# A change to a kernel

A Trainium2 kernel in Tile. Each change is traced through the code before it is run; then its result is given, and at the end why.

## The inputs

From the reference program:

~~~python
kernel_name = 'mk_conv_preact_d4_conv_nchw64_d0df46'
~~~

The reference program's inputs, by name, type and shape:

~~~text
x: float32 [4, 64, 256, 256]
L0_conv_w_in: float32 [384, 64]
L0_conv_w_dw: float32 [384, 1, 3, 3]
L0_conv_fft_filter: float32 [384, 1, 1, 8, 5]
L0_conv_w_out: float32 [64, 192]
L1_conv_kernel: float32 [64, 64, 3, 3]
L2_conv_core: float32 [64, 64, 1, 1]
L2_conv_periphery: float32 [8]
L2_conv_threshold: float32 [1]
L2_conv_scale: float32 [1]
L3_conv_weights1: float32 [64, 64, 16, 16, 2]
L3_conv_weights2: float32 [64, 64, 16, 16, 2]
~~~

## The kernel

This version passes the check below. Parts that the changes do not touch are left out, as marked.

~~~python
from contextlib import ExitStack
from itertools import count
import numpy as np
import concourse.bass as bass
import concourse.tile as tile
from concourse import mybir
from concourse._compat import with_exitstack
F32 = mybir.dt.float32
U32 = mybir.dt.uint32
AF = mybir.ActivationFunctionType
ALU = mybir.AluOpType
PSUM = bass.MemoryType.PSUM
DRAM = bass.MemoryType.DRAM
C = 64
HID = 192
PATCH = 8
MODES = 16
GROUPS = 32
EPS = 1e-5
def _patch_kernel():
    p = PATCH
    h, w = np.meshgrid(np.arange(p), np.arange(p), indexing="ij")
    rows, pick = [], []
# ... lines 24 to 63 left out
    half = np.arange(128) // C
# ... lines 65 to 98 left out
class _Net:
    def __init__(self, ctx, tc, a):
        self.tc, self.nc, self.a = tc, tc.nc, a
        self.B, _, self.H, self.W = a["x"].shape
        nc = self.nc
        cp = self.cp = ctx.enter_context(tc.tile_pool(name="const", bufs=1))
        self.sp = ctx.enter_context(tc.tile_pool(name="stat", bufs=2))
        dp = ctx.enter_context(tc.tile_pool(name="scratch", bufs=1, space=DRAM))
        self.xs = [
            [dp.tile([C, self.H, self.W], F32, tag=f"x{n}_{b}", name=f"x{n}_{b}") for b in range(self.B)]
# ... lines 109 to 114 left out
        self.mhalf = cp.tile([128, 1], F32, name="mhalf")
        nc.vector.memset(self.mhalf, -0.5)
        self.r = [cp.tile([128, self.B], F32, name=f"r{n}") for n in range(4)]
        self.nb = [cp.tile([128, self.B], F32, name=f"nb{n}") for n in range(4)]
    def load(self, name, pool=None):
        src = self.a[name]
        t = (pool or self.cp).tile(list(src.shape), F32, name=f"sb_{name}")
        self.nc.sync.dma_start(t, src)
        return t
    def after(self, dma, ins):
        why = mybir.DependencyInfo(mybir.DependencyClass.Sync, mybir.DependencyReason.DATA)
        self.tc.add_manual_dep(dma.ins, ins.ins.name, why, reason="pace")
    def slot(self, k, name):
        return self.slots.tile([128, 11, self.W + 2], F32, tag=f"y{k}", name=name)
    def next_norms(self):
        for parts in list(self.norms):
            if next(parts, self) is self:
                self.norms.remove(parts)
    def stats_tile(self, name, n):
        return self.sp.tile([128, self.H // 2, 6], F32, tag="bst", name=name)[:, 0:n]
    def group_norm(self, *args):
        for _ in self.group_norm_parts(*args):
            pass
    def sums_parts(self, n, b, acc, c, size):
        nc, sp = self.nc, self.sp
        def aggregate(mv):
            t = sp.tile([128, 2], F32, tag="sums", name=f"sums{n}_{b}")
            nc.vector.tensor_reduce(t, acc.rearrange("p k s -> p s k"), mybir.AxisListType.X, ALU.add)
            nc.vector.tensor_scalar(t, t, 1.0 / size, None, ALU.mult)
            nc.vector.tensor_copy(mv[:, 0:1], t[:, 0:1])
            d = sp.tile([128, 1], F32, tag="sumd", name=f"sumd{n}_{b}")
            nc.vector.tensor_add(d, t[:, 0:1], c)
            nc.vector.tensor_mul(d, d, d)
            nc.vector.tensor_sub(mv[:, 1:2], t[:, 1:2], d)
        return self.group_norm_parts(n, b, aggregate)
    def group_norm_parts(self, n, b, bst, avg=None):
        same, moved = avg or (self.avg, self.avg)
        nc, sp = self.nc, self.sp
        mv = sp.tile([128, 2], F32, tag="mv", name=f"mv{n}_{b}")
# ... lines 154 to 162 left out
        gm = sp.tile([128, 1], F32, tag="gm", name=f"gm{n}_{b}")
        nc.vector.tensor_copy(gm, ps[:, 0:1])
        d = sp.tile([128, 1], F32, tag="gd", name=f"gd{n}_{b}")
        nc.vector.tensor_sub(d, mv[:, 0:1], gm)
        q = sp.tile([128, 1], F32, tag="gq", name=f"gq{n}_{b}")
# ... lines 168 to 173 left out
        v = sp.tile([128, 1], F32, tag="gv", name=f"gvs{n}_{b}")
# ... lines 175 to 178 left out
    def group_norm32_parts(self, n, b, bst):
        nc, sp, avg, sel = self.nc, self.sp, self.avg32, self.sel32
        mv = sp.tile([128, 2, 2], F32, tag="mv2", name=f"mv{n}_{b}")
# ... lines 182 to 186 left out
        rn = sp.tile([128, 2, 2], F32, tag="rn2", name=f"rn{n}_{b}")
        gm = sp.tile([128, 2], F32, tag="gm2", name=f"gm{n}_{b}")
        nc.vector.tensor_copy(gm, ps[:, 0:2])
        d = sp.tile([128, 2], F32, tag="gd2", name=f"gd{n}_{b}")
# ... lines 191 to 196 left out
        v = sp.tile([128, 2], F32, tag="gv2", name=f"gvs{n}_{b}")
# ... lines 198 to 207 left out
    def normalize(self, dst, src, n, b, p0=0, p1=128):
        self.nc.scalar.activation(
            dst, src, AF.Identity, bias=self.nb[n][p0:p1, b : b + 1], scale=self.r[n][p0:p1, b : b + 1]
        )
    def layer0(self, dst):
        with ExitStack() as ctx:
            self._layer0(ctx, dst)
    def _layer0(self, ctx, dst):
        tc, nc, a, B, H, W = self.tc, self.nc, self.a, self.B, self.H, self.W
        pool = lambda name, bufs, **k: ctx.enter_context(tc.tile_pool(name=name, bufs=bufs, **k))
        pp = pool("l0p", 1, space=PSUM)
        turn = count()
        def quad(name):
            return pp.tile([128, 4, 512], F32, tag=f"p{next(turn) % 2}", name=name)
        self.small = lambda name: quad(name)[:, 0, :]
        P = PATCH
        HW2 = W // 2
        NP = H // P
        HC = W // P // 2 + 1
        CW = 2 * HC
        NJ = H // 8
        Q = 32
        NC = 112
        PB = HID // 4
        NR = 11
        L = CW * NR
        NG = PB // 4
        halves = [slice(0, C), slice(C, 128)]
        quarters = [slice(k * Q, (k + 1) * Q) for k in range(4)]
        blocks = [(b, i0) for b in range(B) for i0 in range(-1, NP, NR)]
        NB, NI = len(blocks), len(blocks) // B
        cp = pool("l0c", 1)
        p_xn, p_x, p_st = pool("l0xn", NR + 1), pool("l0x", 2), pool("l0st", 2)
        p_w, p_h = pool("l0w", 4), pool("l0h", 3)
        dr = ctx.enter_context(tc.tile_pool(name="l0d", bufs=1, space=DRAM))
        p_g = ctx.enter_context(tc.tile_pool(name="l0g", bufs=2, space=DRAM))
        wts = [dr.tile([2, 64, 2, Q, NC], F32, name=f"wt{t}") for t in range(HID // C)]
        src_t = a["x"].rearrange("b c (j s r) w -> b c j s r w", r=4, s=2)
        def input_stats(t, k, bst):
            tf = t.rearrange("p r w -> p (r w)")
            n = 4 * W // 512
            for i in range(n):
                nc.vector.bn_stats(bst[:, k * n + i, :], tf[:, i * 512 : (i + 1) * 512])
        new_bst0 = lambda b: self.sp.tile([128, NJ * 4 * W // 512, 6], F32, tag="bst0", name=f"bst0_{b}")
        ctx_a = ExitStack()
        p_a = ctx_a.enter_context(tc.tile_pool(name="l0a", bufs=1))
        p_s = ctx_a.enter_context(tc.tile_pool(name="l0as", bufs=7))
        filt, kext = self.load("filt", p_a), self.load("c_kext", p_a)
        wdw = self.load("w_dw", p_a)
        tab = p_a.tile([128, 6, 5, 225], F32, name="tab")
        kx = p_a.tile([128, 17, 17], F32, name="kx")
        def tables(t):
            ps = self.small(f"kx_{t}")
            nc.tensor.matmul(ps[:, 0:289], filt[:, 128 * t : 128 * (t + 1)], kext, start=True, stop=True)
            nc.vector.tensor_copy(kx.rearrange("p u v -> p (u v)"), ps[:, 0:289])
            at = lambda y, x: kx[:, y : y + 15, x : x + 15]
            for y in range(3):
                w = lambda x: wdw[:, t, 3 * y + x : 3 * y + x + 1]
                o = lambda c: tab[:, y, c].rearrange("p (u v) -> p u v", v=15)
                nc.vector.tensor_scalar(o(0), at(y, 0), w(0), None, ALU.mult)
                nc.vector.tensor_scalar(o(1), at(y, 2), w(2), None, ALU.mult)
                nc.vector.scalar_tensor_tensor(o(2), at(y, 1), w(1), o(0), ALU.mult, ALU.add)
                nc.vector.scalar_tensor_tensor(o(3), at(y, 1), w(1), o(1), ALU.mult, ALU.add)
# ... lines 271 to 275 left out
        ROWS = {"own": {6: 3, 7: 0}, "next": {6: 2, 7: 4}}
        COLS = {"own": {6: 2, 7: 0}, "next": {6: 1, 7: 3}}
# ... lines 278 to 293 left out
        def weights(t, copies):
            for hh in range(2):
                T = p_a.tile([128, 4, 8, NC + Q], F32, tag=f"T{hh}", name=f"T_{t}_{hh}")
# ... lines 297 to 315 left out
        xns, x0, wl, st, gs, bst0s, bst1, loads, rts = ({} for _ in range(9))
        xr = lambda v: v.rearrange("c (i r) w -> r c i w", r=P)
        win = cp.tile([128, 4, 3 * PB], F32, name="win")
        wo1 = cp.tile([128, C], F32, name="wo1")
        wo6 = cp.tile([128, C], F32, name="wo6")
# ... lines 321 to 323 left out
        def load_x(row, p_x=p_x):
            b, i = row
            x0[row] = p_x.tile([128, P, HW2], F32, tag="x", name=f"x0_{b}_{i}")
            for s in range(2):
                nc.sync.dma_start(x0[row][halves[s]], a["x"][b, :, P * i : P * i + P, s * HW2 : (s + 1) * HW2])
        def normalize_x(row):
            b, i = row
            xn = xns[row] = p_xn.tile([128, HW2 // P, P, P], F32, tag="xn", name=f"xn_{b}_{i}")
            self.normalize(
                xn.rearrange("p m r w -> p r m w"), x0.pop(row).rearrange("p r (m w) -> p r m w", w=P), 0, b
            )
        E1, O1, O2, E2 = 0, HC, 1, HC
        def expand(p, kb, t):
            b, i0 = blocks[p]
            ps = quad(f"psu_{p}_{kb}_{t}")
            xn = xns[b, i0 + t]
            for k in range(2):
                for m in range(4):
                    for s in range(2):
                        for odd in range(2):
                            nc.tensor.matmul(
                                ps[halves[1 - odd], 2 * s + k, 2 * PB * m : 2 * PB * (m + 1)],
                                xn[halves[s], 2 * (4 * k + m) + odd].rearrange("p r w -> p (r w)"),
                                win[halves[s], kb, PB * (1 - odd) : PB * (3 - odd)], start=True, stop=True,
                            )
            v = ps[:, :, 0 : 8 * PB].rearrange("p s (m c) -> p c s m", m=4)
            n = 4 * 4
            at = lambda h, o: u[h, :, t * CW + o : t * CW + o + n].rearrange("p c (s m) -> p c s m", s=4)
            first, second = v[:, 0:PB], v[:, PB : 2 * PB]
            nc.scalar.copy(at(slice(0, 128), 1), first)
            lo, hi = halves
            (nc.vector.tensor_copy if t % 2 else nc.scalar.copy)(at(hi, E2 + 1), second[lo])
            nc.vector.tensor_copy(at(lo, O1), second[hi])
        def load_w(j):
            p, k = divmod(j, HID // 8)
            if p >= NB:
                return
            w = wl[j] = p_w.tile([128, 2, 4, NC], F32, tag="w", name=f"w_{j}")
            nc.sync.dma_start(
                w, wts[k // 8][:, :, :, 4 * (k % 8) : 4 * (k % 8) + 4].rearrange("h i k c n -> (h i) k c n")
            )
        UNITS = ((64, 16, 0, 1), (80, 28, 1, 0), (108, 4, 1, 1))
        def cells(h, c, down, right):
            v = u[halves[h], c]
            o, step = (((E1, O1 - E1), (O1, E1 + 1 - O1)), ((E2, O2 - E2), (O2, E2 + 1 - O2)))[h][right]
            return bass.AP(
                tensor=v.tensor, offset=v.offset + down * CW + o, ap=[v.ap[0], [CW, NR], [step, 2], [1, HC]]
            )
        def convolve(p, kb, g):
            ps = quad(f"pc_{p}_{kb}_{g}")
            G = NG * kb + g
            w = wl[p * (HID // 8) + G // 2]
            out = lambda lo, m, k, h: ps[lo : lo + m, 2 * k + h, 0:L].rearrange("p (i x j) -> p i x j", i=NR, x=2)
            for k in range(2):
                for c in range(2):
                    for h in range(2):
                        nc.tensor.matmul(
                            out(C * c, C, k, h), w[halves[h], k, 2 * (G % 2) + c, 0:C], cells(h, 4 * g + 2 * k + c, 0, 0),
                            start=True, stop=False, tile_position=(h * C, c * C), skip_group_check=True,
                        )
            for n, (c0, m, down, right) in enumerate(UNITS):
                for k in range(2):
                    for c in range(2):
                        q = C * c + Q * (1 - k)
                        for h in range(2):
                            nc.tensor.matmul(
                                out(q, m, k, h), w[halves[h], k, 2 * (G % 2) + c, c0 : c0 + m],
                                cells(h, 4 * g + 2 * k + c, down, right),
                                start=False, stop=(n == 2), tile_position=(h * C, q), skip_group_check=True,
                            )
            h = p_h.tile([128, 2, L], F32, tag="h", name=f"h_{p}_{kb}_{g}")
            v = ps.rearrange("p (k h) n -> p h k n", h=2)[:, :, :, 0:L]
            nc.scalar.activation(h, v[:, 0], AF.Gelu)
            nc.vector.tensor_mul(h, h, v[:, 1])
            if p not in gs:
                gs[p] = p_g.tile([2, HID // 2, 2 * Q, L], F32, tag="g", name=f"g_{p}")
            nc.gpsimd.dma_start(gs[p][:, 2 * G : 2 * G + 2].rearrange("k c p l -> (c p) k l"), h)
        def planes(r):
            if r < 5:
                return [(0, 6 * r, 0, 6), (1, 4 + 2 * r, 6, 2)]
            if r == 5:
                return [(0, 30, 0, 2), (1, 28, 2, 4), (1, 14, 6, 2)]
            return [(1, 16 + 6 * (r - 6), 0, 6), (1, 2 * (r - 6), 6, 2)]
        def rows_in(p, r):
            b, i0 = blocks[p]
            lo, hi = (max(0, -i0), NR) if r < P - 1 else (0, min(NR, NP - 1 - i0))
            return lo, hi, i0 + lo + (r == P - 1), (r + 1) % P
        def load_g(p, r, half):
            pools, queues = sources[p == NB - 1], (nc.sync, (nc.sync, nc.scalar)[p == NB - 1])
            g1 = pools[0].tile([128, 4, L], F32, tag="g1", name=f"g1_{p}_{r}_{half}")
            g6 = pools[1].tile([128, 2, L], F32, tag="g6", name=f"g6_{p}_{r}_{half}")
            loads[p, r, half] = g1, g6
            q0 = 4 * half
            for x, p0, q, n in planes(r):
                part = lambda lo, m: (max(q, lo), min(q + n, lo + m))
                for k in range(2):
# ... lines 420 to 423 left out
                    for s in range(2):
                        lo, hi = part(q0 + 2 * s, 2)
                        if lo < hi:
                            queues[k].dma_start(
                                g6[quarters[2 * s + k], lo - q0 - 2 * s : hi - q0 - 2 * s],
                                gs[p][k, C : HID // 2, at + lo : at + hi],
                            )
        def load_r(p, r):
            lo, hi, j0, rr = rows_in(p, r)
            rt = rts[p, r] = sources[p == NB - 1][2].tile([128, NR, HW2], F32, tag="r", name=f"r_{p}_{r}")[:, 0 : hi - lo]
            for s in range(2):
                nc.sync.dma_start(
                    rt[halves[s]], xr(a["x"][blocks[p][0]])[rr][:, j0 : j0 + hi - lo, s * HW2 : (s + 1) * HW2]
                )
        def load_unit(p, r):
            if p < 0 or p >= NB:
                return
            load_r(p, r)
            for half in range(2):
                load_g(p, r, half)
        def project(p, r):
            b, i0 = blocks[p]
            lo, hi, j0, rr = rows_in(p, r)
            m = hi - lo
            po = quad(f"po_{p}_{r}")
            rt = rts.pop((p, r))
            n = m * 16
            def moving(g, q, s):
                d = q < 7
                o, step = (O1 + 8 * s, E1 + 1 - O1) if d else (E1 + 8 * s, O1 - E1)
                return bass.AP(
                    tensor=g.tensor, offset=g.offset + lo * CW + o, ap=[g.ap[0], [CW, m], [1, 8], [step, 2]]
                )
            out = lambda q, s: po[halves[s], q // 2, n * (q % 2) : n * (q % 2 + 1)].rearrange(
                "p (i j x) -> p i j x", i=m, x=2
            )
            for half in range(2):
                g1, g6 = loads.pop((p, r, half))
                for q in range(4 * half, 4 * half + 4):
                    for s in range(2):
                        nc.tensor.matmul(
                            out(q, s), wo1, moving(g1[:, q % 4], q, s), start=(q % 2 == 0), stop=False,
                            skip_group_check=True,
                        )
                for q in (0, 2, 1, 3):
                    for s in range(2):
                        k = q // 2
                        nc.tensor.matmul(
                            out(4 * half + q, s), wo6[halves[k]], moving(g6[halves[k], q % 2], 4 * half + q, s),
                            start=False, stop=True, tile_position=(k * C, s * C), skip_group_check=True,
                        )
            rv = rt.rearrange("p i (j w) -> p w (i j)", w=P)
            pv = po[:, :, 0 : 2 * n].rearrange("p b (k n) -> p b k n", k=2)
            v = rv[:, 1:7].rearrange("p (b k) n -> p b k n", k=2)
            nc.vector.tensor_add(v, v, pv[:, 0:3])
            v = bass.AP(tensor=rv.tensor, offset=rv.offset + 7, ap=[rv.ap[0], [-7, 2], rv.ap[2]])
            nc.vector.tensor_add(v, v, pv[:, 3])
            if b not in bst1:
                bst1[b] = (self.stats_tile(f"bst1_{b}", 72), count())
            bst, slot = bst1[b]
            for k in range(0, m, 4):
                v = rt[:, k : min(k + 4, m)].rearrange("p i w -> p (i w)")
                nc.vector.bn_stats(bst[:, next(slot), :], v)
            if p % NI == NI - 1 and r == P - 1:
                self.norms.append(self.group_norm_parts(1, b, bst))
            for s in range(2):
                nc.gpsimd.dma_start(xr(dst[b])[rr][:, j0 : j0 + m, s * HW2 : (s + 1) * HW2], rt[halves[s]])
        def load_stats(b, j):
            t = st[b, j] = p_st.tile([128, 4, W], F32, tag="st", name=f"st{b}_{j}")
            for s in range(2):
                nc.sync.dma_start(t[halves[s]], src_t[b, :, j, s])
        def next_stats(b, j):
            if b not in bst0s:
                bst0s[b] = new_bst0(b)
            input_stats(st.pop((b, j)), j, bst0s[b])
            if j == NJ - 1:
                self.norms.append(self.group_norm_parts(0, b, bst0s.pop(b)))
        ordered = tc.manual_schedule(
            engines={
# ... lines 503 to 505 left out
        with ordered:
# ... lines 507 to 510 left out
            def first_stats(k):
                if k >= NJ:
                    return
                t = parts[k] = p_s.tile([128, 4, W], F32, tag="x", name=f"st_{k}")
                nc.sync.dma_start(t.rearrange("p r w -> p (r w)"), flat[:, 4 * W * k : 4 * W * (k + 1)])
            for k in range(7):
                first_stats(k)
            copies = [nc.scalar.copy, nc.gpsimd.tensor_copy, nc.scalar.copy]
            for k in range(NJ):
                if k % 10 == 0 and k < 30:
                    tables(k // 10)
                    weights(k // 10, copies)
                input_stats(parts.pop(k), k, bst0)
                first_stats(k + 7)
            rows = rows_of(0)
            for row in rows[:7]:
                load_x(row, p_s)
            for s in range(2):
                nc.sync.dma_start(win[halves[s]], a["w_in"].rearrange("c (k n) -> c k n", k=4))
                nc.sync.dma_start(wo6[halves[s]], a["w_out"][128:HID])
            nc.sync.dma_start(wo1, a["w_out"][0:128])
            for row in rows[7:9]:
                load_x(row)
            for j in range(3):
                load_w(j)
            self.group_norm(0, 0, bst0, avgs)
            for k, row in enumerate(rows):
                normalize_x(row)
                if 7 <= k < 9:
                    load_x(rows[k + 2])
            ctx_a.close()
            p_1, p_6 = (pool(n, 2, side="right") for n in ("l0g1", "l0g6"))
            p_r = pool("l0r", 2, side="right")
            ctx_u = ExitStack()
            u = ctx_u.enter_context(tc.tile_pool(name="l0u", bufs=1))
            u = u.tile([128, PB, (NR + 1) * CW + 2], F32, name="u")
            sources = [[p_1, p_6, p_r]]
            rows_u = u[:, :, 0 : (NR + 1) * CW].rearrange("p c (t w) -> p c t w", w=CW)
            lo, hi = halves
            nc.gpsimd.memset(rows_u[lo, :, :, E1], 0.0)
            nc.gpsimd.memset(rows_u[lo, :, :, O1 + HC - 1], 0.0)
            nc.gpsimd.memset(rows_u[hi, :, :, 0], 0.0)
            nc.gpsimd.memset(rows_u[hi, :, :, E2], 0.0)
            nc.gpsimd.memset(u[:, :, (NR + 1) * CW :], 0.0)
            for p in range(NB + 1):
                units = iter(range(P if p > 0 else 0))
                ahead = 1
                if p == NB:
                    ctx_u.close()
                    sources.append([pool("l0g1e", 6), pool("l0g6e", 6), pool("l0re", 3)])
                    ahead = 3
                for r in range(ahead):
                    load_unit(p - 1, r)
                def unit():
                    r = next(units, None)
                    if r is None:
                        return
                    project(p - 1, r)
                    if r + ahead < P:
                        load_unit(p - 1, r + ahead)
# ... lines 571 to 576 left out
                b, i0 = blocks[p]
                rows = rows_of(p)
                after = rows_of(p + 1) if p + 1 < NB else []
                fresh = [row for row in after if row not in xns]
                for t in (0, NR):
                    if not 0 <= i0 + t < NP:
                        nc.gpsimd.memset(rows_u[:, :, t], 0.0)
                nk = [] if b + 1 >= B else list(range(p % NI * NJ // NI, (p % NI + 1) * NJ // NI))
                loaded = []
                for kb in range(4):
                    for t in range(NR + 1):
                        if 0 <= i0 + t < NP:
                            expand(p, kb, t)
                    unit()
                    for g in range(NG):
                        G = NG * kb + g
                        if g % 2 == 0:
                            load_w(p * (HID // 8) + G // 2 + 3)
                        if kb == 3 and g < 2 and g < len(fresh):
                            load_x(fresh[g])
                        convolve(p, kb, g)
                        self.next_norms()
                        if g == NG // 2:
                            unit()
                        if kb < 3:
                            if g % 3 == 2 and nk:
                                k = nk.pop(0)
                                load_stats(b + 1, k)
                                loaded.append(k)
                            if g % 3 == 1 and loaded:
                                next_stats(b + 1, loaded.pop(0))
                        else:
                            for k in loaded[:1]:
                                next_stats(b + 1, loaded.pop(0))
                            if 0 <= g - 1 < len(fresh):
                                k = g - 1
                                normalize_x(fresh[k])
                                if k + 2 < len(fresh):
                                    load_x(fresh[k + 2])
                for row in rows:
                    if row not in after:
                        xns.pop(row)
    def layer1(self, src, dst):
        with ExitStack() as ctx:
            self._layer1(ctx, src, dst)
    def _layer1(self, ctx, src, dst):
        tc, nc, a, B, H, W = self.tc, self.nc, self.a, self.B, self.H, self.W
        pool = lambda name, bufs, **k: ctx.enter_context(tc.tile_pool(name=name, bufs=bufs, **k))
        cp, p_t = pool("l1c", 1), pool("l1t", 2)
        p_s, p_o, pp = pool("l1s", 2), pool("l1o", 3), pool("l1p", 1, space=PSUM)
        p_i = pool("l1i", 2)
        turn = count()
        def pair(name):
            return pp.tile([128, 2, 512], F32, tag=f"p{next(turn) % 4}", name=name)
        self.small = lambda name: pair(name)[:, 0, :]
        rows2 = lambda t: t.rearrange("p s (r w) -> p s r w", r=2)
        W1 = W + 1
        halves = [slice(0, C), slice(C, 128)]
# ... lines 635 to 638 left out
        NI = len(its)
        xt, ts, ms, sums, outs, acc, folded = ({} for _ in range(7))
        def load(n):
            if n >= NI:
                return
            b, r0 = its[n]
            x = xt[n] = self.slot(n % 2, f"x1_{n}")[:, 0:10, 0:W]
            for s in range(2):
                top = r0 + 8 * s - 1
                i0, i1 = max(0, -top), min(10, H - top)
                nc.sync.dma_start(x[halves[s], i0:i1], src[b][:, top + i0 : top + i1, :])
        for n in range(3):
            load(n)
        wk = cp.tile([128, 3, 3, C], F32, name="wk")
        for s in range(2):
            nc.sync.dma_start(wk[halves[s]], a["k3"])
        gs = [wk[:, 0]] + [cp.tile([128, 3, C], F32, name=f"wg{k}") for k in range(2)] + [wk[:, 2]]
        side = cp.tile([128, 3, C], F32, name="wside")
# ... lines 657 to 660 left out
        half = cp.tile([128, C], F32, name="half")
        for s in range(2):
            nc.vector.tensor_scalar(half[halves[s]], self.ident[halves[s], halves[s]], 0.5, None, ALU.mult)
        junk = cp.tile([128, 2, 4, W], F32, name="junk")
        def fold(b):
            r = self.r[1][:, b : b + 1]
            t = p_i.tile([128, 2], F32, tag="i", name=f"i_{b}")
            nc.vector.reciprocal(t[:, 0:1], r)
            nc.vector.scalar_tensor_tensor(t[:, 1:2], self.nb[1][:, b : b + 1], -1.0, t[:, 0:1], ALU.mult, ALU.mult)
            w = p_i.tile([128, 2, C], F32, tag="w", name=f"wi_{b}")
            nc.vector.scalar_tensor_tensor(w[:, 0], half, t[:, 0:1], gs[1][:, 1], ALU.mult, ALU.add)
            nc.vector.tensor_scalar(w[:, 1], half, t[:, 0:1], None, ALU.mult)
            nc.vector.tensor_sub(w[:, 1], gs[2][:, 1], w[:, 1])
            folded[b] = t[:, 1:2], w
# ... lines 675 to 690 left out
        def transform(n, *which):
# ... lines 692 to 694 left out
            if n not in ts:
                ts[n] = p_t.tile([128, 4, 4, W + 2], F32, tag="t", name=f"t_{n}")
# ... lines 697 to 718 left out
        def fetch(n):
            t = sums[n, 1] = p_s.tile([128, 2, 512], F32, tag="s1", name=f"s1_{n}")
            nc.scalar.activation(t, ms.pop((n, 1)), AF.Identity, bias=folded[its[n][0]][0])
        def middle(n):
            m1, m2 = sums.pop((n, 1)), ms.pop((n, 2))
            for i, op in ((0, nc.vector.tensor_add), (3, nc.vector.tensor_sub)):
                t = sums[n, i] = p_s.tile([128, 2, 512], F32, tag=f"s{i}", name=f"s{i}_{n}")
                op(t, m1, m2)
        def result(n, i):
            if n not in outs:
                outs[n] = p_o.tile([128, 2, 4, W], F32, tag="o", name=f"o1_{n}")
            r = i // 3
            nc.vector.tensor_add(
                outs[n][:, :, r : r + 3 : 2], rows2(ms.pop((n, i))), rows2(sums.pop((n, i)))
            )
        def finish(n):
# ... lines 735 to 739 left out
            if k == 0:
                acc[b] = self.sp.tile([128, H // 16, 2], F32, tag="acc", name=f"acc_{b}")
            nc.scalar.activation(junk, o, AF.Identity, accum_out=acc[b][:, k, 0:1])
            if k == 0:
                acc["c", b] = self.sp.tile([128, 1], F32, tag="accc", name=f"accc_{b}")
# ... lines 745 to 776 left out
    def layer2(self, src, dst):
        with ExitStack() as ctx:
            self._layer2(ctx, src, dst)
    def _layer2(self, ctx, src, dst):
        tc, nc, a, B, H, W = self.tc, self.nc, self.a, self.B, self.H, self.W
        pool = lambda name, bufs, **k: ctx.enter_context(tc.tile_pool(name=name, bufs=bufs, **k))
# ... lines 783 to 786 left out
        def pair(name):
            return pp.tile([128, 2, 512], F32, tag=f"p{next(turn) % 4}", name=name)
        self.small = lambda name: pair(name)[:, 0, :]
        rows2 = lambda t: t.rearrange("p z (r w) -> p z r w", r=2)
        Q = 32
        W1 = W + 1
        halves = [slice(0, C), slice(C, 128)]
        quarters = [slice(k * Q, (k + 1) * Q) for k in range(4)]
        z = p_z.tile([128, 2, 10, W + 2], F32, name="z")
        its = [(b, r0) for b in range(B) for r0 in range(0, H, 32)]
        NI = len(its)
        xt, xn, rt, q, masks, sels, po, bst = ({} for _ in range(8))
        def load(n, g, s, ins=None):
            if n >= NI:
                return
            b, r0 = its[n]
            if s == 0:
                xt[n, g] = self.slot(((2 * n + g) % 3) % 2, f"x2_{n}_{g}")[:, 0:10, 0:W]
            top = r0 + 16 * g + 8 * s - 1
            i0, i1 = max(0, -top), min(10, H - top)
            d = nc.sync.dma_start(xt[n, g][halves[s], i0:i1], src[b][:, top + i0 : top + i1, :])
            if ins:
                self.after(d, ins)
# ... lines 810 to 815 left out
        ones = cp.tile([128, Q], F32, name="ones")
        nc.vector.memset(ones, 1.0)
        peri, thr, scl = self.load("peri", cp), self.load("thr", cp), self.load("scl", cp)
        nthr = cp.tile([128, 1], F32, name="nthr")
        nc.vector.tensor_scalar(nthr, thr, -1.0, None, ALU.mult)
        wc = cp.tile([128, C], F32, name="wc")
        for s in range(2):
            nc.sync.dma_start(wc[halves[s]], a["core"])
        eye = cp.tile([128, Q], F32, name="eye2")
# ... lines 825 to 827 left out
        wp = cp.tile([128, 8, Q], F32, name="wp")
# ... lines 829 to 831 left out
        def outer(t, n, h, j):
            b, r0 = its[n]
            v = t[b].rearrange("(q p) (g x) w -> p g q (x w)", q=2, g=H // 16)
            g0, x0 = r0 // 16, (8 * h + 2 * j) * W
            return v[:, g0 : g0 + 2, :, x0 : x0 + 2 * W]
        def load_r(n, h, g, ins=None):
            if n >= NI:
                return
            if g == 0:
                rt[n, h] = p_r.tile([128, 2, 2, 2 * W], F32, tag="r", name=f"r2_{n}_{h}")
            for j in range(4):
                d = nc.sync.dma_start(rt[n, h][quarters[j], g], outer(src, n, h, j)[:, g])
                if ins:
                    self.after(d, ins)
# ... lines 846 to 861 left out
        def differ(n, g, k):
# ... lines 863 to 871 left out
            d = p_q.tile([128, 9, W1], F32, tag="q", name=f"q_{n}_{g}_{k}")
# ... lines 873 to 893 left out
        def compare(n, g, *steps):
            if n >= NI:
                return
            if "d" in steps:
                d = q["d", n, g] = p_d.tile([128, 2, 2 * W], F32, tag="d", name=f"d_{n}_{g}")
                nc.scalar.activation(rows2(d), po.pop(("d", n, g)), AF.Identity, bias=nthr)
            if "m" in steps:
                d = q.pop(("d", n, g))
                m = masks[n, g] = p_m.tile([128, 2, 2 * W], F32, tag=f"m{g}", name=f"m_{n}_{g}")
                nc.vector.tensor_scalar(m, d, scl, 0.0, ALU.mult, ALU.is_gt)
        def convolve(n):
            if n >= NI:
                return
            for k in range(5):
                ps = rows2(pair(f"psz_{n}_{k}"))
                for h in range(2):
                    for g in range(2):
                        nc.tensor.matmul(
                            ps[halves[g], h], wc[halves[h]], xn[n, g][halves[h], 2 * k : 2 * k + 2, 1:W1],
                            start=True, stop=True, tile_position=(h * C, g * C),
                        )
                nc.scalar.copy(z[:, :, 2 * k : 2 * k + 2, 1:W1], ps)
        def tap(ps, w, n, h, dy, dx, **flags):
            for g in range(2):
                for k in range(2):
                    i = 2 * g + k
                    for j in range(4):
                        ins = nc.tensor.matmul(
                            rows2(ps[g])[quarters[j], k], w[quarters[i]],
                            z[quarters[i], h, 2 * j + dy : 2 * j + dy + 2, dx : dx + W],
                            tile_position=(i * Q, j * Q), **flags,
                        )
            return ins
        def centre(n, h):
            ps = [pair(f"zero_{n}_{h}_{g}") for g in range(2)]
            tap(ps, eye, n, h, 1, 1, start=True, stop=True)
            for g in range(2):
                t = sels[n, h, g] = p_s.tile([128, 2, 2 * W], F32, tag="s", name=f"sel_{n}_{h}_{g}")
                nc.scalar.copy(t, ps[g])
        def periphery(n, h, loads={}):
            ps = po["o", n, h] = [pair(f"one_{n}_{h}_{g}") for g in range(2)]
            for k, (dy, dx) in enumerate(taps):
                ins = tap(ps, wp[:, k], n, h, dy, dx, start=(k == 0), stop=(k == 7))
                for f, args in loads.get(k, ()):
                    f(*args, ins)
        def select(n, h):
            ps = po.pop(("o", n, h))
            for g in range(2):
                m = masks[n, g][:, h : h + 1].broadcast_to([128, 2, 2 * W])
                nc.vector.copy_predicated(sels[n, h, g], m.bitcast(U32), ps[g])
        def add_residual(n, h):
            for g in range(2):
                r = rt[n, h][:, g]
                nc.vector.tensor_add(r, r, sels.pop((n, h, g)))
            for j in range(4):
                for g in range(2):
                    nc.gpsimd.dma_start(outer(dst, n, h, j)[:, g], rt[n, h][quarters[j], g])
        def statistics(n, h, *gs):
            b, r0 = its[n]
            if b not in bst:
                bst[b] = self.stats_tile(f"bst3_{b}", H // 4).rearrange("p (k n) s -> p k n s", k=2)
            r = rt[n, h]
            for g in gs:
                for k in range(2):
                    nc.vector.bn_stats(bst[b][:, k, r0 // 8 + 2 * g + h, :], r[:, g, k])
            if r0 + 32 == H and h == 1 and 1 in gs:
                self.norms.append(self.group_norm32_parts(3, b, bst.pop(b)))
# ... lines 961 to 1013 left out
    def layer3(self, src, dst):
        with ExitStack() as ctx:
            self._layer3(ctx, src, dst)
    def _layer3(self, ctx, src, dst):
        tc, nc, a, B, H, W = self.tc, self.nc, self.a, self.B, self.H, self.W
        pool = lambda c, name, bufs, **k: c.enter_context(tc.tile_pool(name=name, bufs=bufs, **k))
        M = MODES
        NH, NW = H // 128, W // 128
        CC, NK = 4, 2
        NX, NY = 8, 5
        turn = count()
        def load(b, c0, name, x=None):
            if x is None:
# ... lines 1027 to 1030 left out
                else:
                    x = p_k.tile([128, CC, NH, W], F32, tag="k", name=name)
# ... lines 1033 to 1041 left out
        def load_again(i, pool=None):
            k, (b, c0) = (i - NX) % (NX + NY), parts[i]
            name, x = f"x4_{b}_{c0}", None
            if k in (0, 2):
                bigs[:] = [p_b.tile([128, 2, CC, NH, W], F32, tag="b", name=f"b4_{i}")]
            if k < 4:
                x = bigs[0][:, k % 2]
            elif k < NY:
                x = pool.tile([128, CC, NH, W], F32, tag="x", name=name)
            again[i] = load(b, c0, name, x)
# ... lines 1052 to 1054 left out
        ew = cp.tile([128, NW, 2, 2 * M], F32, name="ew")
        nc.sync.dma_start(ew, a["c_ew"].rearrange("n p r f -> p n r f"))
        ei, iw = self.load("c_ei", cp), self.load("c_iw", cp)
        xm = cp.tile([128, 2, M, M, 2, B], F32, name="xm")
        om = cp.tile([128, M, B, 3, M], F32, name="om")
        halves = [slice(0, C), slice(C, 128)]
        with ExitStack() as c2:
# ... lines 1062 to 1066 left out
            self.small = lambda name: ps_m.tile([128, 512], F32, tag="m", name=name)
            def load_w(k0):
                wt = wts[k0] = p_w.tile([128, 2, NK, M * C], F32, tag="w", name=f"wt_{k0}")
                nc.sync.dma_start(wt, a["wf"][:, :, k0 : k0 + NK])
            NG = C // CC
            ahs, ms, xws = {}, {}, {}
            ah_of = lambda b, n: ahs[b][n].rearrange("p (s g k r) c -> p g r k s c", s=2, g=4, k=4)
            def along_h(b, c0):
                x = first.pop(c0, None) if b == 0 else None
                x = xs[b, c0] = x or load(b, c0, f"x3_{b}_{c0}")
                ps = ps_a.tile([128, 2, W], F32, tag="a", name=f"psa_{b}_{c0}")
                for n in range(NH):
                    for j in range(2):
                        nc.tensor.matmul(
                            ps[halves[j]], eh[:, n, :], x[:, 2 * j : 2 * j + 2, n, :],
                            start=(n == 0), stop=(n == NH - 1),
                        )
                m = ms[b, c0] = p_a.tile([128, 2, W], F32, tag="m", name=f"a_{b}_{c0}")
                nc.scalar.copy(m, ps)
            def turned(b, c0):
                if c0 == 0:
                    ahs[b] = [p_b.tile([128, 4 * M, C], F32, tag="b", name=f"ah_{b}_{n}") for n in range(NW)]
                m = ms.pop((b, c0))
                pt = ps_t.tile([128, NW, 2, 2, 4 * M], F32, tag="t", name=f"psat_{b}_{c0}")
# ... lines 1091 to 1101 left out
            def along_w(b):
                psx = ps_x.tile([128, 4, 128], F32, tag="x", name=f"psx_{b}")
# ... lines 1104 to 1112 left out
                xw = xws[b] = p_a.tile([128, 4, 128], F32, tag="m", name=f"xw_{b}")
                nc.scalar.copy(xw, psx)
            def spread(b):
                ahs.pop(b)
                xw = xws.pop(b)
                pxt = ps_x.tile([128, 2, 4, 4, 2 * M], F32, tag="xt", name=f"psxt_{b}")
# ... lines 1119 to 1155 left out
            for k0 in range(0, M, NK):
# ... lines 1157 to 1159 left out
                ps = ps_a.tile([128, 2, W], F32, tag="a", name=f"psm_{k0}").rearrange("p k w -> p (k w)")
# ... lines 1161 to 1172 left out
        with ExitStack() as c2:
# ... lines 1174 to 1177 left out
            def modes(b):
                tm = p_tm.tile([2 * M, 128, 2, M], F32, tag="t", name=f"tm_{b}")
                for ri in range(2):
                    for k0 in range(0, M, 4):
                        ps = ps_t.tile([2 * M, 4, 128], F32, tag="t", name=f"pst_{b}_{ri}_{k0}")
                        for k in range(4):
                            nc.tensor.transpose(ps[:, k, :], om[:, k0 + k, b, ri : ri + 2].rearrange("p r k -> p (r k)"), self.ident)
                        nc.vector.tensor_copy(
                            tm[:, :, ri, k0 : k0 + 4], ps.rearrange("p k s -> p s k")
                        )
                return tm
            for i, (b, c0) in enumerate(parts):
# ... lines 1190 to 1198 left out
                for o0 in range(c0, c0 + CC, 4):
                    psz = ps_z.tile([128, H], F32, tag="z", name=f"psz_{b}_{o0}")
# ... lines 1201 to 1205 left out
                    z = p_z.tile([128, NH, 128], F32, tag="z", name=f"z_{b}_{o0}")
                    nc.scalar.copy(z.rearrange("p n h -> p h n"), psz.rearrange("p (h n) -> p h n", n=NH))
                    for o in range(4):
                        q = slice(32 * o, 32 * o + 32)
                        psy = ps_y.tile([128, NH, W], F32, tag="y", name=f"psy3_{b}_{o0}_{o}")
# ... lines 1211 to 1222 left out
def kernel_body(ctx: ExitStack, tc: tile.TileContext, a, out):
    net = _Net(ctx, tc, a)
    x1, x2, x3 = net.xs
    net.layer0(x1)
    net.slots = ctx.enter_context(tc.tile_pool(name="slot", bufs=2))
    net.layer1(x1, x2)
    net.layer2(x2, x3)
    net.layer3(x3, out)
def kernel(**inputs):
    import concourse.bacc as bacc
    from concourse.bass_utils import run_bass_kernel_spmd
    B, _, H, W = inputs["x"].shape
    data = {**_layouts(inputs), **_constants(H, W)}
    nc = bacc.Bacc("TRN2", target_bir_lowering=False, num_devices=1)
    arrays, aps = {}, {}
    for name, v in data.items():
        arrays[f"in_{name}_dram"] = v
        aps[name] = nc.dram_tensor(f"in_{name}_dram", v.shape, mybir.dt.from_np(v.dtype), kind="ExternalInput").ap()
    out = nc.dram_tensor("out_0_dram", (B, C, H, W), F32, kind="ExternalOutput").ap()
# ... lines 1242 to 1246 left out
~~~

## The check

Each version is built for the chip and then run in the instruction-level simulator with its race detector on. The run must end, and the outputs must be finite and agree with the reference within bounds. A version can fail by a data race, a semaphore race, a deadlock, NaN or inf, wrong values, a read of memory that it has not written, or a refusal by the build. The simulator fills memory that was never written with NaN and refuses most reads of bytes that still belong to an earlier tile. Tile gives a tile its slot at its first write; tiles of one tag take their slots in the order in which the code first writes them, while other ready work may be reordered; a deadlock over slots is found when the kernel is built.

## Change 1, to the kernel above

~~~diff
--- before.py
+++ after.py
@@ -237,8 +237,8 @@
         blocks = [(b, i0) for b in range(B) for i0 in range(-1, NP, NR)]
         NB, NI = len(blocks), len(blocks) // B
         cp = pool("l0c", 1)
-        p_xn, p_x, p_st = pool("l0xn", NR + 1), pool("l0x", 2), pool("l0st", 2)
-        p_w, p_h = pool("l0w", 4), pool("l0h", 3)
+        p_xn, p_x = pool("l0xn", NR + 1), pool("l0x", 4)
+        p_w, p_h = pool("l0w", 3), pool("l0h", 4)
         dr = ctx.enter_context(tc.tile_pool(name="l0d", bufs=1, space=DRAM))
         p_g = ctx.enter_context(tc.tile_pool(name="l0g", bufs=2, space=DRAM))
         wts = [dr.tile([2, 64, 2, Q, NC], F32, name=f"wt{t}") for t in range(HID // C)]
@@ -352,8 +352,10 @@
             first, second = v[:, 0:PB], v[:, PB : 2 * PB]
             nc.scalar.copy(at(slice(0, 128), 1), first)
             lo, hi = halves
-            (nc.vector.tensor_copy if t % 2 else nc.scalar.copy)(at(hi, E2 + 1), second[lo])
+            k = PB * 7 // 12
+            nc.scalar.copy(at(hi, E2 + 1)[:, 0:k], second[lo, 0:k])
             nc.vector.tensor_copy(at(lo, O1), second[hi])
+            nc.vector.tensor_copy(at(hi, E2 + 1)[:, k:], second[lo, k:])
         def load_w(j):
             p, k = divmod(j, HID // 8)
             if p >= NB:
@@ -448,30 +450,32 @@
             po = quad(f"po_{p}_{r}")
             rt = rts.pop((p, r))
             n = m * 16
-            def moving(g, q, s):
-                d = q < 7
-                o, step = (O1 + 8 * s, E1 + 1 - O1) if d else (E1 + 8 * s, O1 - E1)
+            def moving(g, bank, s, x):
+                at = lambda q: (O1 + 8 * s, E1 + 1 + 8 * s)[x] if q < 7 else (E1 + 8 * s, O1 + 8 * s)[x]
+                o, d = at(2 * bank), at(2 * bank + 1) - at(2 * bank)
                 return bass.AP(
-                    tensor=g.tensor, offset=g.offset + lo * CW + o, ap=[g.ap[0], [CW, m], [1, 8], [step, 2]]
+                    tensor=g.tensor, offset=g.offset + lo * CW + o, ap=[g.ap[0], [L + d, 2], [CW, m], [1, 8]]
                 )
-            out = lambda q, s: po[halves[s], q // 2, n * (q % 2) : n * (q % 2 + 1)].rearrange(
-                "p (i j x) -> p i j x", i=m, x=2
-            )
+            out = lambda bank, s, x: po[halves[s], bank, 0 : 2 * n].rearrange(
+                "p (q i j x) -> p x q i j", q=2, i=m, x=2
+            )[:, x]
             for half in range(2):
                 g1, g6 = loads.pop((p, r, half))
-                for q in range(4 * half, 4 * half + 4):
-                    for s in range(2):
-                        nc.tensor.matmul(
-                            out(q, s), wo1, moving(g1[:, q % 4], q, s), start=(q % 2 == 0), stop=False,
-                            skip_group_check=True,
-                        )
-                for q in (0, 2, 1, 3):
-                    for s in range(2):
-                        k = q // 2
-                        nc.tensor.matmul(
-                            out(4 * half + q, s), wo6[halves[k]], moving(g6[halves[k], q % 2], 4 * half + q, s),
-                            start=False, stop=True, tile_position=(k * C, s * C), skip_group_check=True,
-                        )
+                for k in range(2):
+                    for x in range(2):
+                        for s in range(2):
+                            nc.tensor.matmul(
+                                out(2 * half + k, s, x), wo1, moving(g1[:, 2 * k], 2 * half + k, s, x),
+                                start=(x == 0), stop=False, skip_group_check=True,
+                            )
+                for x in range(2):
+                    for k in range(2):
+                        for s in range(2):
+                            nc.tensor.matmul(
+                                out(2 * half + k, s, x), wo6[halves[k]],
+                                moving(g6[halves[k], 0], 2 * half + k, s, x),
+                                start=False, stop=True, tile_position=(k * C, s * C), skip_group_check=True,
+                            )
             rv = rt.rearrange("p i (j w) -> p w (i j)", w=P)
             pv = po[:, :, 0 : 2 * n].rearrange("p b (k n) -> p b k n", k=2)
             v = rv[:, 1:7].rearrange("p (b k) n -> p b k n", k=2)
@@ -489,7 +493,7 @@
             for s in range(2):
                 nc.gpsimd.dma_start(xr(dst[b])[rr][:, j0 : j0 + m, s * HW2 : (s + 1) * HW2], rt[halves[s]])
         def load_stats(b, j):
-            t = st[b, j] = p_st.tile([128, 4, W], F32, tag="st", name=f"st{b}_{j}")
+            t = st[b, j] = p_x.tile([128, 4, W], F32, tag="x", name=f"st{b}_{j}")
             for s in range(2):
                 nc.sync.dma_start(t[halves[s]], src_t[b, :, j, s])
         def next_stats(b, j):
@@ -513,6 +517,10 @@
                     return
                 t = parts[k] = p_s.tile([128, 4, W], F32, tag="x", name=f"st_{k}")
                 nc.sync.dma_start(t.rearrange("p r w -> p (r w)"), flat[:, 4 * W * k : 4 * W * (k + 1)])
+            for s in range(2):
+                nc.sync.dma_start(win[halves[s]], a["w_in"].rearrange("c (k n) -> c k n", k=4))
+                nc.sync.dma_start(wo6[halves[s]], a["w_out"][128:HID])
+            nc.sync.dma_start(wo1, a["w_out"][0:128])
             for k in range(7):
                 first_stats(k)
             copies = [nc.scalar.copy, nc.gpsimd.tensor_copy, nc.scalar.copy]
@@ -525,19 +533,13 @@
             rows = rows_of(0)
             for row in rows[:7]:
                 load_x(row, p_s)
-            for s in range(2):
-                nc.sync.dma_start(win[halves[s]], a["w_in"].rearrange("c (k n) -> c k n", k=4))
-                nc.sync.dma_start(wo6[halves[s]], a["w_out"][128:HID])
-            nc.sync.dma_start(wo1, a["w_out"][0:128])
-            for row in rows[7:9]:
+            for row in rows[7:11]:
                 load_x(row)
-            for j in range(3):
+            for j in range(2):
                 load_w(j)
             self.group_norm(0, 0, bst0, avgs)
             for k, row in enumerate(rows):
                 normalize_x(row)
-                if 7 <= k < 9:
-                    load_x(rows[k + 2])
             ctx_a.close()
             p_1, p_6 = (pool(n, 2, side="right") for n in ("l0g1", "l0g6"))
             p_r = pool("l0r", 2, side="right")
@@ -591,28 +593,28 @@
                     for g in range(NG):
                         G = NG * kb + g
                         if g % 2 == 0:
-                            load_w(p * (HID // 8) + G // 2 + 3)
-                        if kb == 3 and g < 2 and g < len(fresh):
-                            load_x(fresh[g])
+                            load_w(p * (HID // 8) + G // 2 + 2)
                         convolve(p, kb, g)
                         self.next_norms()
                         if g == NG // 2:
                             unit()
                         if kb < 3:
-                            if g % 3 == 2 and nk:
-                                k = nk.pop(0)
-                                load_stats(b + 1, k)
-                                loaded.append(k)
-                            if g % 3 == 1 and loaded:
-                                next_stats(b + 1, loaded.pop(0))
-                        else:
-                            for k in loaded[:1]:
-                                next_stats(b + 1, loaded.pop(0))
-                            if 0 <= g - 1 < len(fresh):
-                                k = g - 1
-                                normalize_x(fresh[k])
-                                if k + 2 < len(fresh):
-                                    load_x(fresh[k + 2])
+                            if g % 3 == 0:
+                                if len(loaded) == 2 or not nk:
+                                    for k in loaded[: 1 if nk else 2]:
+                                        next_stats(b + 1, loaded.pop(0))
+                                if nk:
+                                    k = nk.pop(0)
+                                    load_stats(b + 1, k)
+                                    loaded.append(k)
+                            if kb == 2 and g == NG - 1:
+                                for row in fresh[:4]:
+                                    load_x(row)
+                        elif 0 <= g - 1 < len(fresh):
+                            k = g - 1
+                            normalize_x(fresh[k])
+                            if k + 4 < len(fresh):
+                                load_x(fresh[k + 4])
                 for row in rows:
                     if row not in after:
                         xns.pop(row)
~~~

### Trace

1. Diff, in order.
 - Pools: `l0st` goes, `l0x` 2→4 buffers, `l0w` 4→3, `l0h` 3→4.
 - `expand`: the copy `second[lo]` into u's upper half is split at channel `PB * 7 // 12`, between ScalarE and VectorE.
 - `project`: `moving` and `out` now cover two q and one x each, instead of one q and both x; the loops and `start` change.
 - `load_stats`: tile from `p_x`, tag "x".
 - Prologue: `win`, `wo6`, `wo1` loads move earlier; `rows[7:11]` are loaded at once; `load_w` runs for 2; the in-loop `load_x` goes.
 - Main loop: `load_w` lookahead is 2; stats loads and uses get a new cadence; fresh rows are loaded four ahead.

2. Sizes. `CW` must hold 16 columns per parity, so HC = 17, CW = 34, L = 374, HW2 = 128, W = 256. An x tile is 8·128·4 = 4096 B and a stats tile 4·256·4 = 4096 B, so the shared tag does not grow. l0st −8192, l0x +8192, l0w −3584 (2·4·112·4), l0h +2992 (2·374·4). The sum falls by 592 B before padding, so space does not refuse it.

3. Split copy. k = 48·7//12 = 28. ScalarE writes channels 0..27 of `at(hi, E2 + 1)` from `second[lo, 0:k]`, VectorE 28..47 from `second[lo, k:]`. Together they are the old range, with no overlap. Do both engines touch one PSUM bank together? They read the same four banks of one quad, and two reads from different engines collide on silicon, per the PSUM page of the Trainium skill. Both are ordinary accesses to one Tile tile, and Tile serializes same-bank pairs of two engines. The operands are PSUM to SBUF in fp32, legal on both engines.

4. `moving`. Old q<7: x=0 at O1+8s, x=1 at E1+1+8s. Old q=7: x=0 at E1+8s, x=1 at O1+8s. New bank 0, x=0: o = 17+8s, d = 0, step 374 to the next plane. New bank 3, x=0: o = 17+8s, d = 0−17 = −17, so q=7 starts at plane+0+8s. New bank 3, x=1: o = 1+8s, d = 17−1 = 16, so q=7 starts at plane+17+8s. All equal the old starts. Planes: `g1[:, 2 * k]` plus L is g1 plane 2k+1; q = 4·half+2k gives q%4 = 2k. For g6, plane 0 plus L is plane 1, matching the old `q % 2`. The last element with m=11, s=1 is 10·34+24+7 = 371 < 374, inside the plane.

5. `out`. 2n = 32m ≤ 352 columns, within a bank. "(q i j x)" puts q at stride n = 16m, i at 16, j at 2, x at 1, the same address as the old form. Shape [64, 2, m, 8] matches the moving shape. `pv` reads columns 0..2n unchanged.

6. Accumulation bits. Bank 0, half 0: x=0,s=0 with start clears the bits of that bank on partitions 0..63 and writes even columns; x=0,s=1 does the same on 64..127. x=1 without start finds odd columns clear and overwrites, the rule of the PSUM page in the Trainium skill. Could x=0's start come after an x=1 write? The x loop encloses s, so no. The wo6 matmuls follow both x of both banks and add. Row tiles k=0 and k=1 write banks 2·half and 2·half+1, so neighbouring matmuls of different row tiles are in different banks. The return to k=0 for x=1 goes back to row tile 0 in its own bank. No collision.

7. Prologue. `rows_of(0)` covers i = 0..10, eleven rows. Seven use `p_s` (7 buffers, freed by stats), four use `p_x` (4 buffers), so all are loaded before `normalize_x` pops them. `win`, `wo1`, `wo6` are allocated and written before their first readers in `expand` and `project`.

8. Weights ring. Loads 0 and 1 precede; G=0 loads 2, filling three slots. G=2 loads 3 into the slot of 0, last read by `convolve` at G=1, already issued. G=46 loads j+25, i.e. item 1 of the next p; the next G=0 loads item 2. Every `wl[p*24 + G//2]` exists when read, and no load waits for a later convolve.

9. Stats cadence. NI = 3; nk has 10, 11, 11 items; trips at g = 0,3,6,9 give 12 over kb 0..2. With 11: trips 1 and 2 load; trips 3..11 consume one then load one; trip 12 consumes two. With 10: trip 11 consumes the last two. At most two stats tiles live, none after kb=2, g=9. At kb=2, g=11, four `load_x` take all four slots, whose earlier readers are already issued. In kb=3, g=1 normalizes fresh[0] then loads fresh[4]; g=11 normalizes fresh[10], the last of 11. Nothing stays live into the next p, so the merged ring does not lock even under the fixed order.

10. Are `self.r[0]` and `self.nb[0]` of batch b+1 written before `normalize_x` reads them? Old: the 11th use fell at kb=2, g=10, after its `next_norms`; calls at g=11, kb=3 g=0 and g=1 came first, three in all. New: last use at kb=2, g=9, then calls at g=10, 11, 0, 1: four. A set of parts that fitted in three fits in four.

11. Does the shift move a PSUM hold? The run of `expand` quads and a unit between kb=2 g=11 and kb=3 g=0 formerly fell between calls 1 and 2, now between 2 and 3. With one buffer per quad tag and a fixed order, a part that yields between the norm's matmul and its copy `gm` would then lock. Where the yields stand in `group_norm_parts` is left out, so this stays an open risk, not a finding.

12. `xn` ring: 12 buffers; the rows of p that are not also rows of p+1 are last read by `expand(p, 3, t)`, before the first fresh normalize. `h` with 4 buffers only loosens.

13. Weighing. No printed line gives a fault. The riskiest new accesses are the shared `p_x` ring, closed by the trip count ending at kb=2, g=9, and the two-plane AP, closed by `[L + d, 2]` reproducing the old starts. The residue is the unseen yield position, which would give a deadlock. The forecast is that the version passes.

Verdict before the run: it passes the check (chance of passing: 80 in 100).

### Result

The version passed the check. It also gave the right result on a Trainium2 chip.

## Why change 1 passed

A near version read memory that it had not written, or went out of bounds:

~~~text
RuntimeError: Attempt to read data for sbuf tensor nb0_89 (id: 15) accessed memory that's uninitialized
~~~

From that version to this one:

~~~diff
--- before.py
+++ after.py
@@ -600,5 +600,5 @@
                             unit()
                         if kb < 3:
-                            if g % 3 == 2:
+                            if g % 3 == 0:
                                 if len(loaded) == 2 or not nk:
                                     for k in loaded[: 1 if nk else 2]:
~~~

The place where this could most easily break is the first `normalize_x(fresh[k])` of a new batch. It runs at kb=3, g=1, and reads `self.nb[0]` and `self.r[0]`. The group norm that fills those columns is queued when `next_stats` reaches `j == NJ - 1`, and it then advances one part per `self.next_norms()`.

With `if g % 3 == 0:` the third block of a batch has 11 stats tiles and 12 trips. The last trip, at kb=2, g=9, consumes two tiles. Calls at g=10, g=11, kb=3 g=0 and g=1 follow before the read, four in all. The old cadence consumed its last tile at g=10 and left three calls.

The near version's `if g % 3 == 2:` puts the twelfth trip at kb=2, g=11, after that g's call. Only two calls precede the read, and the message names `nb0_89` as uninitialized. Likely the norm needs a third call to write it; its yields are left out. The order of calls and reads comes from the code, and the refusal of unwritten memory from the message.

The rewritten `project` keeps the old addresses through `[L + d, 2]`. Its loop order is new: within a bank, x=0 with `start=(x == 0)` runs for both s before x=1, so no start clears bits that an x=1 write has set.

The trace in hindsight. The forecast was right. Step 10 decided it: three calls before, four now, and both counts recount correctly. It rested on the passing kernel's three being enough, since the parts are unseen.

Step 4 is false in one number: "10·34+24+7 = 371". The start for s=1, x=0 is `O1 + 8 * s` = 25, so the last element is 340+25+7 = 372, still below 374.

Step 11 rested on left-out yields in `group_norm_parts`; the pass settles that doubt, as no slot deadlock arose. The other counts hold: 592 B less, twelve trips, three weight slots.

To carry over. When a change moves the work that queues a step-by-step computation, count the advancing calls left between its last enqueue and the first read of its result, taking the call's place within the loop body into account.
